# Layered network with narrow, banded and masked attention, GLU and experts

A Trainium2 kernel in raw Bass, and a series of changes to it. Each change is traced through the code, then its result is given.

`program` loads activations, context and weights into SBUF over the sync queue, then runs `narrow_stage`, `norm_stage`, two passes of `wide_stage` and `glu_stage`, a second `narrow_stage` with a mask, and `expert_stage`. Each stage opens its tensors in an `ExitStack`, so its buffers are released when the stage ends and later stages use the space again. Inside a stage each compute engine that takes part runs its own `Fori` loop; a narrow stage makes 16 trips and handles two sequences per trip in buffers indexed by `u`. Counting semaphores such as `stats_ready` and `rstd_ready` order the engines, with thresholds computed from the trip index. `Chain` numbers tagged instructions on `dve_chain` or `pool_chain`, so that an engine can wait for its own earlier results.

## The inputs

The reference program's inputs, by name, type and shape:

~~~text
x: float32 [32, 128, 128]
ctx_1024: float32 [32, 128, 128]
mask_Bx1xSxS2_ik0: int32 [32, 1, 128, 128]
L0_xattn_Wqkv: float32 [384, 128]
L0_xattn_Wout: float32 [128, 128]
L0_xattn_b_out: float32 [128]
L0_xattn_Wgate: float32 [128, 128]
L0_xattn_b_gate: float32 [128]
L0_xattn_gamma: float32 [128]
L0_xattn_beta: float32 [128]
L0_ffn_wqkv: float32 [2, 128, 1536]
L0_ffn_q_scale: float32 [2, 64]
L0_ffn_k_scale: float32 [2, 64]
L0_ffn_wo: float32 [2, 512, 128]
L0_ffn_ln_g: float32 [2, 128]
L0_ffn_ln_b: float32 [2, 128]
L0_ffn_w1: float32 [2, 128, 682]
L0_ffn_b1: float32 [2, 682]
L0_ffn_w2: float32 [2, 341, 128]
L0_ffn_b2: float32 [2, 128]
L1_xattn_Wq: float32 [128, 128]
L1_xattn_bq: float32 [128]
L1_xattn_Wk: float32 [128, 128]
L1_xattn_bk: float32 [128]
L1_xattn_Wv: float32 [128, 128]
L1_xattn_bv: float32 [128]
L1_xattn_Wo: float32 [128, 128]
L1_xattn_bo: float32 [128]
L1_ffn_gate_w: float32 [128, 8]
L1_ffn_gate_b: float32 [8]
L1_ffn_sw1: float32 [128, 128]
L1_ffn_sb1: float32 [128]
L1_ffn_sw2: float32 [128, 128]
L1_ffn_sb2: float32 [128]
L1_ffn_w1: float32 [8, 128, 128]
L1_ffn_b1: float32 [8, 128]
L1_ffn_w2: float32 [8, 128, 128]
L1_ffn_b2: float32 [8, 128]
~~~

## The kernel

This version passes the check below. Parts that the changes do not touch are left out, as marked.

~~~python
from contextlib import ExitStack
import concourse.bass as bass
import numpy as np
from concourse import mybir
F32 = mybir.dt.float32
BF16 = mybir.dt.bfloat16
I32 = mybir.dt.int32
U32 = mybir.dt.uint32
ALU = mybir.AluOpType
ACT = mybir.ActivationFunctionType
AX = mybir.AxisListType
P = 128
NSEQ = 32
PAIRS = NSEQ // 2
GROUP = 4
STEPS = NSEQ // GROUP // 2
NH, ND = 16, 8
WH, WD = 8, 64
SLOT = 64
LAYERS = 2
HID = 341
CHUNKS = [(0, 128), (128, 128), (256, HID - 256)]
EXPERTS = 8
EPS = 1e-5
MASKED = -1e9
CF = {}
# ... lines 27 to 31 left out
CF_COLS = _at
CB = {}
# ... lines 34 to 37 left out
CB_COLS = _at
def settle(eng, passed):
    eng.sem_inc(passed, 1)
class Chain:
    def __init__(self, eng, sem, step, per_step):
        self.eng, self.sem, self.base, self.per_step, self.n = eng, sem, step * per_step, per_step, 0
    def tag(self, ins):
        ins.then_inc(self.sem, 1)
        self.n += 1
    def wait(self):
        self.eng.wait_ge(self.sem, self.base + self.n)
    def end(self):
        assert self.n == self.per_step, (self.n, self.per_step)
def slot_head(slot):
    return 8 * (slot // 8) + 2 * (slot % 4) + slot % 8 // 4
def narrow_stage(nc, g, first):
    tag = "n1_" if first else "n2_"
    with ExitStack() as ctx:
        def sb(name, shape, dt):
            return ctx.enter_context(nc.sbuf_tensor(tag + name, shape, dt))
        def ps(name, shape, dt):
            return ctx.enter_context(nc.psum_tensor(tag + name, shape, dt))
        def sem(name):
            return ctx.enter_context(nc.semaphore(tag + name))
# ... lines 62 to 70 left out
        rstd = sb("rstd", [P, 4], F32)
        minus_half = g["minus_half"]
        xn = [sb(f"xn{u}", [P, P], F32) for u in range(2)]
        z_in = [sb(f"z_in{u}", [P, 2, P], F32) for u in range(2)]
        xT = [sb(f"xT{u}", [P, 2, P], F32) for u in range(2)]
        rot = [sb(f"rot{u}", [P, 2 * P], F32) for u in range(2)]
        rot_b = [sb(f"rot_b{u}", [P, 2 * P], F32) for u in range(2)]
        rest = [sb(f"rest{u}", [P, 2 * P], F32) for u in range(2)]
        rest2 = [sb(f"rest2{u}", [P, 2 * P], F32) for u in range(2)]
        stack = [sb(f"stack{u}", [P, 2, NH, SLOT], BF16) for u in range(2)]
# ... lines 81 to 135 left out
        def heads(ap, n=4):
            return ap.unsqueeze(1).broadcast_to([P, n, P])
        block = ctx.enter_context(nc.Block())
        @block.vector
        def _(dve):
            with dve.Fori(0, PAIRS) as it:
                ch = Chain(dve, dve_chain, it, 19 if first else 14)
                for u in range(2):
                    if not first:
                        xb = x_all[:, 2 * it + u, :]
                        ch.tag(dve.tensor_tensor(xb, xb, z_all[:, 2 * it + u, :], ALU.add))
                if not first:
                    ch.wait()
                    settle(dve, g["passed"])
                for u in range(2):
                    last = dve.bn_stats(stats[:, u, 0, :], x_all[:, 2 * it + u, :])
                    if first:
                        last = dve.bn_stats(stats[:, u, 1, :], ctx_all[:, 2 * it + u, :])
                ch.tag(last)
                ch.wait()
                settle(dve, g["passed"])
                for u in range(2):
                    last = dve.bn_aggr(mv[:, u, 0, :], stats[:, u, 0, :])
                    if first:
                        last = dve.bn_aggr(mv[:, u, 1, :], stats[:, u, 1, :])
                last.then_inc(stats_ready, 1)
                if not first:
                    for u in range(2):
                        ch.tag(dve.tensor_scalar(neg_mask[u][:, :], g["mask"][:, 2 * it + u, :], 0.0, MASKED,
# ... lines 165 to 169 left out
                    for u in range(2):
                        dve.tensor_scalar(q_scale[u][:, :], row_max[u][:, :], 0.0, float(ND) ** -0.5,
                                          ALU.is_equal, ALU.mult).then_inc(mask_ready, 1)
                dve.wait_ge(rstd_ready, it * (2 if first else 1) + 1)
                if first:
                    for u in range(2):
                        ch.tag(dve.tensor_scalar(xn[u][:, :], x_all[:, 2 * it + u, :], mv[:, u, 0, 0:1],
                                                 rstd[:, 2 * u:2 * u + 1], ALU.subtract, ALU.mult))
                    for u in range(2):
                        dve.tensor_scalar(z_in[u][:, 1, :], ctx_all[:, 2 * it + u, :], mv[:, u, 1, 0:1],
                                          rstd[:, 2 * u + 1:2 * u + 2], ALU.subtract,
                                          ALU.mult).then_inc(ctx_ready, 1)
                    ch.wait()
# ... lines 183 to 188 left out
                    for u in range(2):
                        last = dve.bn_aggr(mv[:, u, 0, :], stats[:, u, 0, :])
                    last.then_inc(stats_ready, 1)
                    dve.wait_ge(rstd_ready, it * 2 + 2)
                    for u in range(2):
                        dve.tensor_scalar(z_in[u][:, 0, :], xn[u][:, :], mv[:, u, 0, 0:1],
                                          rstd[:, 2 * u:2 * u + 1], ALU.subtract, ALU.mult).then_inc(z_ready, 1)
                else:
                    for u in range(2):
                        dve.tensor_scalar(z_in[u][:, 0, :], x_all[:, 2 * it + u, :], mv[:, u, 0, 0:1],
                                          rstd[:, 2 * u:2 * u + 1], ALU.subtract, ALU.mult).then_inc(z_ready, 1)
                for u in range(2):
                    dve.wait_ge(qkv_ready, it * 2 + u + 1)
                    qk = misc[u][:, 0:2 * P]
                    if first:
                        ch.tag(dve.tensor_tensor(rot[u][:, :], qk, cf[:, CF["rope_c"]], ALU.mult))
                        ch.tag(dve.tensor_tensor(
                            rot_b[u][:, :].rearrange("p (h t r) -> p h t r", t=2, r=4),
                            qk.rearrange("p (h t r) -> p h t r", t=2, r=4)[:, :, ::-1, :],
                            cf[:, CF["rope_s"]].rearrange("p (h t r) -> p h t r", t=2, r=4), ALU.mult))
                        ch.wait()
                        dve.tensor_tensor(rot[u][:, :], rot[u][:, :], rot_b[u][:, :],
                                          ALU.add).then_inc(rot_ready, 1)
                    else:
                        dve.wait_ge(mask_ready, it * 2 + 2)
                        dve.tensor_scalar(rot[u][:, 0:P], qk[:, 0:P], q_scale[u][:, 0:1], None, ALU.mult)
# ... lines 215 to 239 left out
                    dve.wait_ge(o_ready, it * 2 + u + 1)
                    o = obank[u][:, :].rearrange("p (h r) -> p h r", r=32)
                    ch.tag(dve.reciprocal(rsum[u][:, :], o[:, :, ND]))
                    ch.wait()
                    dve.tensor_tensor(att[u][:, :].rearrange("p (h r) -> p h r", r=ND), o[:, :, 0:ND],
                                      rsum[u][:, :].unsqueeze(2).broadcast_to([P, NH, ND]),
                                      ALU.mult).then_inc(att_ready, 1)
                for u in range(2):
                    xb = x_all[:, 2 * it + u, :]
                    if first:
                        dve.wait_ge(gate_ready, it * 2 + u + 1)
                        ch.tag(dve.tensor_tensor(mix[u][:, 0, :], misc[u][:, 256:384], xn[u][:, :], ALU.subtract))
                        ch.wait()
                        ch.tag(dve.scalar_tensor_tensor(out=mix[u][:, 1, :], in0=gate[u][:, :], scalar=1.0,
                                                        in1=mix[u][:, 0, :], op0=ALU.add, op1=ALU.mult))
                        ch.wait()
                        dve.scalar_tensor_tensor(out=mix[u][:, 2, :], in0=mix[u][:, 1, :], scalar=0.5,
                                                 in1=xn[u][:, :], op0=ALU.mult, op1=ALU.add).then_inc(g["mixed"], 1)
                        dve.wait_ge(g["mixed"], it * 2 + u + 1)
                        last = dve.tensor_tensor(xb, xb, mix[u][:, 2, :], ALU.add)
                    else:
                        dve.wait_ge(ao_ready, it * 2 + u + 1)
                        last = dve.tensor_tensor(xb, xb, misc[u][:, P:2 * P], ALU.add)
                ch.tag(last)
                ch.end()
        @block.gpsimd
        def _(pool):
            pairs = lambda buf: buf[:, 0:4].rearrange("p (u s) -> p u s", u=2)
            for u in range(2):
                pool.memset(stack[u][:, :, :, :], 0.0)
                pool.memset(vaug[u][:, :, :], 0.0).then_inc(pool_chain, 1)
            pool.wait_ge(pool_chain, 2)
            for u in range(2):
                pool.memset(vaug[u][:, :, ND:ND + 1], 1.0).then_inc(pool_chain, 1)
            pool.wait_ge(pool_chain, 4)
            with pool.Fori(0, PAIRS) as it:
                ch = Chain(pool, pool_chain, it, 10 if first else 9)
                ch.base = ch.base + 4
                for n in range(2 if first else 1):
                    pool.wait_ge(stats_ready, it * (2 if first else 1) + n + 1)
                    settle(pool, g["passed"])
                    of = slice(0, 2 if first else 1)
                    ch.tag(pool.tensor_scalar(pairs(var_eps)[:, :, of], mv[:, :, of, 1], EPS, 1.0,
                                              ALU.add, ALU.mult))
                    ch.wait()
                    pool.tensor_tensor(pairs(rstd)[:, :, of], pairs(var_eps)[:, :, of], pairs(minus_half)[:, :, of],
                                       ALU.pow).then_inc(rstd_ready, 1)
                for u in range(2):
                    pool.wait_ge(rot_ready, it * 2 + u + 1)
                    settle(pool, g["passed"])
                    def cast(out, src):
                        return pool.tensor_scalar(out, src, 1.0, 0.0, ALU.mult, ALU.add)
                    def slots(which, a, b, step=1):
                        v = stack[u][:, which, :, 0:6 * ND].rearrange("p h (s r) -> p h s r", r=ND)
                        return v[:, :, a:b:step, :]
                    def part(buf, which, n):
                        v = buf[u][:, which * P:(which + 1) * P].rearrange("p (h r) -> p h r", r=ND)
                        return v.unsqueeze(2).broadcast_to([P, NH, n, ND])
                    both = lambda s: stack[u][:, :, :, s * ND:(s + 1) * ND]
                    whole = lambda buf: buf[u][:, :].rearrange("p (a h r) -> p a h r", a=2, r=ND)
                    cast(slots(0, 0, 3), part(rot, 0, 3))
                    cast(slots(1, 0, 4, 3), part(rot, 1, 2))
                    ch.tag(cast(slots(1, 5, 6), part(rot, 1, 1)))
                    ch.wait()
                    ch.tag(pool.tensor_tensor(whole(rest), whole(rot), both(0), ALU.subtract))
                    ch.wait()
                    settle(pool, g["passed"])
                    cast(slots(0, 3, 5), part(rest, 0, 2))
                    ch.tag(cast(slots(1, 1, 5, 3), part(rest, 1, 2)))
                    ch.wait()
                    ch.tag(pool.tensor_tensor(whole(rest2), whole(rest), both(4), ALU.subtract))
                    ch.wait()
                    settle(pool, g["passed"])
                    cast(slots(0, 5, 6), part(rest2, 0, 1))
                    cast(slots(1, 2, 3), part(rest2, 1, 1)).then_inc(split_ready, 1)
                ch.end()
        @block.scalar
        def _(act):
            with act.Fori(0, PAIRS) as it:
                if not first:
                    for u in range(2):
                        act.activation(z_in[u][:, 1, :], ctx_all[:, 2 * it + u, :], ACT.Copy).then_inc(ctx_ready, 1)
                for u in range(2):
                    act.wait_ge(zT_ready, it * 2 + u + 1)
                    zT = misc[u][:, 0:2 * P]
                    out = xT[u][:, :, :].rearrange("p s t -> p (s t)")
                    if first:
                        act.activation(out, zT, ACT.Identity, scale=g["cols"][:, 0:1],
                                       bias=g["cols"][:, 1:2]).then_inc(xT_ready, 1)
                    else:
                        act.activation(neg_maskT[u][:, :], misc[u][:, 448:512].bitcast(BF16), ACT.Copy)
                        act.activation(out, zT, ACT.Copy).then_inc(xT_ready, 1)
# ... lines 332 to 348 left out
                for u in range(2):
                    act.wait_ge(attT_psum, it * 2 + u + 1)
                    act.activation(attT[u][:, :], misc[u][:, 0:P], ACT.Copy).then_inc(attT_ready, 1)
                if first:
                    for u in range(2):
                        act.wait_ge(ao_ready, it * 2 + u + 1)
# ... lines 355 to 361 left out
        def _(pe):
            def stack_pair(u, h):
                rows = slice(SLOT * (h % 2), SLOT * (h % 2) + SLOT)
                return qT[u][rows, h // 2, :], kT[u][rows, h // 2, :]
            with pe.Fori(0, PAIRS) as it:
                for u in range(2):
                    pe.wait_ge(z_ready, it * 2 + u + 1)
                    pe.wait_ge(ctx_ready, it * 2 + u + 1)
                    if not first:
                        pe.wait_ge(mask_ready, it * 2 + u + 1)
                        pe.transpose(misc[u][:, 448:512].bitcast(BF16), neg_mask[u][:, :], identb)
                    pe.transpose(misc[u][:, 0:P], z_in[u][:, 0, :], ident)
                    pe.transpose(misc[u][:, P:2 * P], z_in[u][:, 1, :], ident).then_inc(zT_ready, 1)
                for u in range(2):
                    pe.wait_ge(xT_ready, it * 2 + u + 1)
                    for into, which, at in ((misc[u][:, 0:P], 0, 0), (misc[u][:, P:2 * P], 1, P),
                                            (obank[u][:, 0:P], 1, 2 * P)):
                        if not first:
                            pe.matmul(into, ones_row[0:1, :], g["row_n2"][0:1, at:at + P], start=True, stop=False)
                        last = pe.matmul(into, xT[u][:, which, :], wqkv[:, at:at + P], start=first, stop=True)
                    last.then_inc(qkv_ready, 1)
                for u in range(2):
# ... lines 384 to 391 left out
                for c in range(2):
                    for u in range(2):
                        if c == 0:
                            pe.wait_ge(qT_ready, it * 2 + u + 1)
                            pe.wait_ge(kT_ready, it * 2 + u + 1)
                        else:
                            pe.wait_ge(max_done, it * 4 + u + 1)
                        for half in range(2):
                            if not first:
                                pe.matmul(tile[u][:, 512 * half:512 * half + 512], identb, heads(neg_mask[u][:, :]),
                                          start=True, stop=False, skip_group_check=True)
                        for j in range(8):
                            slot = 4 * (j % 2) + j // 2
                            q, k = stack_pair(u, slot_head(8 * c + slot))
                            last = pe.matmul(tile[u][:, P * slot:P * (slot + 1)], q, k, start=first, stop=True,
                                             skip_group_check=True)
                        last.then_inc(scores_ready, 1)
# ... lines 409 to 412 left out
                def shifted_scores(u, c):
                    for half in range(2):
                        bank = tile[u][:, 512 * half:512 * half + 512]
                        if first:
                            for t in range(3):
                                pe.matmul(bank, identb, heads(bias3[:, t, :]), start=(t == 0), stop=False,
                                          skip_group_check=True)
                        else:
                            pe.matmul(bank, identb, heads(neg_maskT[u][:, :]), start=True, stop=False,
                                      skip_group_check=True)
# ... lines 423 to 431 left out
                def values(u, c):
                    for h in range(8 * c, 8 * c + 8):
                        row = 32 * (h % 4)
                        slot = 8 * c + 4 * (h % 2) + h % 8 // 2
                        last = pe.matmul(obank[u][row:row + 32, P * (h // 4):P * (h // 4) + P], vaug[u][:, h, :],
                                         prob[u][:, slot, :], start=True, stop=True)
                    return last
                for u in range(2):
                    pe.wait_ge(shiftT_ready, it * 2 + u + 1)
# ... lines 441 to 457 left out
                for u in range(2):
                    pe.wait_ge(attT_ready, it * 2 + u + 1)
                    if first:
                        pe.matmul(misc[u][:, 2 * P:3 * P], ones_row[0:1, :], g["row_n1"][0:1, 0:P],
                                  start=True, stop=False)
                        pe.matmul(misc[u][:, 2 * P:3 * P], attT[u][:, :], wout, start=False, stop=True)
                        pe.matmul(misc[u][:, P:2 * P], wout, attT[u][:, :], start=True,
                                  stop=True).then_inc(ao_ready, 1)
                    else:
                        pe.matmul(misc[u][:, P:2 * P], ones_row[0:1, :], g["row_n2"][0:1, 3 * P:4 * P],
                                  start=True, stop=False)
                        pe.matmul(misc[u][:, P:2 * P], attT[u][:, :], wout, start=False,
                                  stop=True).then_inc(ao_ready, 1)
                if first:
                    for u in range(2):
                        pe.wait_ge(aoT_ready, it * 2 + u + 1)
# ... lines 474 to 477 left out
def norm_stage(nc, g):
    N = 2 * GROUP
    with ExitStack() as ctx:
        stats = ctx.enter_context(nc.sbuf_tensor("nz_stats", [P, N, 6], F32))
        mv = ctx.enter_context(nc.sbuf_tensor("nz_mv", [P, N, 2], F32))
        var_eps = ctx.enter_context(nc.sbuf_tensor("nz_var_eps", [P, N], F32))
        rstd = ctx.enter_context(nc.sbuf_tensor("nz_rstd", [P, N], F32))
        stats_ready = ctx.enter_context(nc.semaphore("nz_stats_ready"))
        rstd_ready = ctx.enter_context(nc.semaphore("nz_rstd_ready"))
        dve_chain = ctx.enter_context(nc.semaphore("nz_dve_chain"))
        pool_chain = ctx.enter_context(nc.semaphore("nz_pool_chain"))
        block = ctx.enter_context(nc.Block())
        @block.vector
        def _(dve):
            with dve.Fori(0, NSEQ // N) as it:
                ch = Chain(dve, dve_chain, it, 1)
                for n in range(N):
                    last = dve.bn_stats(stats[:, n, :], g["x"][:, N * it + n, :])
                ch.tag(last)
                ch.wait()
                settle(dve, g["passed"])
                for n in range(N):
                    last = dve.bn_aggr(mv[:, n, :], stats[:, n, :])
                last.then_inc(stats_ready, 1)
                dve.wait_ge(rstd_ready, it + 1)
                for n in range(N):
                    dve.tensor_scalar(g["z"][:, N * it + n, :], g["x"][:, N * it + n, :], mv[:, n, 0:1],
                                      rstd[:, n:n + 1], ALU.subtract, ALU.mult)
                ch.end()
        @block.gpsimd
        def _(pool):
            with pool.Fori(0, NSEQ // N) as it:
                ch = Chain(pool, pool_chain, it, 1)
                pool.wait_ge(stats_ready, it + 1)
                settle(pool, g["passed"])
                ch.tag(pool.tensor_scalar(var_eps[:, :], mv[:, :, 1], EPS, 1.0, ALU.add, ALU.mult))
                ch.wait()
                pool.tensor_tensor(rstd[:, :], var_eps[:, :], g["minus_half"][:, 0:N], ALU.pow).then_inc(rstd_ready, 1)
                ch.end()
WIDE_SEMS = ["wqkv_loaded", "wo_loaded", "gain_loaded", "tables_ready", "dve_chain", "pool_chain", "zc_ready",
# ... lines 518 to 521 left out
def wide_stage(nc, g, layer, s):
    with ExitStack() as ctx:
        def sb(name, shape, dt):
            return ctx.enter_context(nc.sbuf_tensor("w_" + name, shape, dt))
        def ps(name, shape, dt):
            return ctx.enter_context(nc.psum_tensor("w_" + name, shape, dt))
# ... lines 528 to 531 left out
        IN = WH * WD
# ... lines 533 to 562 left out
        def _(sp):
            one = bass.ds(layer, 1)
            sp.dma_start(wqkv[:, :], g["d_wqkv"][one, :, :].rearrange("a p n -> p (a n)")).then_inc(
                s["wqkv_loaded"], 16)
            sp.dma_start(wo[:, :, :], g["d_wo"][one, :, :].rearrange("a (c p) n -> p (a c) n", p=P)).then_inc(
                s["wo_loaded"], 16)
            for k, name in enumerate(("d_qs", "d_ks")):
                sp.dma_start(qk_gain[:, k, :], g[name][one, :].broadcast_to([P, WD])).then_inc(s["gain_loaded"], 16)
# ... lines 571 to 637 left out
        def _(pool):
            for u in range(2):
                pool.memset(values1[u][:, :, WD:WD + 1], 1.0).then_inc(s["edges_ready"], 1)
            pool.wait_ge(s["tables_ready"], layer + 1)
            settle(pool, g["passed"])
            with pool.Fori(0, PAIRS) as it:
                n = n0 + it
                ch = Chain(pool, s["pool_chain"], n, 2)
                for u in range(2):
                    pool.wait_ge(s["raw_ready"], n * 2 + u + 1)
                    for a in range(2):
                        for t in range(2):
                            half = lambda buf, t: buf[u][:, a * IN:(a + 1) * IN].rearrange(
                                "p (h t r) -> p h t r", h=WH, t=2)[:, :, t, :]
                            table = rot_s[:, a, t * WD // 2:(t + 1) * WD // 2].unsqueeze(1).broadcast_to(
                                [P, WH, WD // 2])
                            last = pool.tensor_tensor(half(half_turn, t), half(raw, 1 - t), table, ALU.mult)
                    last.then_inc(s["half_turn_ready"], 1)
                    pool.wait_ge(s["norm2_ready"], n * 2 + u + 1)
                    settle(pool, g["passed"])
                    ch.tag(pool.tensor_scalar(clipped[u][:, :], norm2[u][:, :], 1e-24, 1.0, ALU.max, ALU.mult))
                    ch.wait()
                    pool.tensor_tensor(inv_norm[u][:, :], clipped[u][:, :], g["minus_half"][:, 0:2 * WH],
                                       ALU.pow).then_inc(s["inv_norm_ready"], 1)
                ch.end()
# ... lines 663 to 714 left out
                def pair(u, h):
                    rows = slice(WD * (h % 2), WD * (h % 2) + WD)
                    return qkT[u][rows, h // 2, :], qkT[u][rows, WH // 2 + h // 2, :]
                def shared(ap):
                    return ap.unsqueeze(1).broadcast_to([P, 4, P])
# ... lines 720 to 772 left out
GLU_SEMS = ["before_ready", "w1_loaded", "w2_loaded", "b1_loaded", "b2_loaded", "ln_loaded", "first_row_zero",
            "dve_chain", "pool_chain", "stats_ready", "rstd_ready", "hn_ready", "lin_ready", "gel_ready",
            "gated_ready", "y_ready", "turn_ready", "hT_ready", "gate_ready"]
def glu_stage(nc, g, layer, s):
    with ExitStack() as ctx:
        def sb(name, shape, dt):
            return ctx.enter_context(nc.sbuf_tensor("m_" + name, shape, dt))
        def ps(name, shape, dt):
            return ctx.enter_context(nc.psum_tensor("m_" + name, shape, dt))
        z_all, cf, ones_row = g["z"], g["cf"], g["ones_row"]
        ident = cf[:, CF["ident"]]
        N = GROUP * P
# ... lines 785 to 805 left out
        def _(sp):
            one = bass.ds(layer, 1)
            for k in range(4):
                seqs = slice(NSEQ // 4 * k, NSEQ // 4 * (k + 1))
                sp.dma_start(before[1:P, seqs, :], z_all[0:P - 1, seqs, WD:P]).then_inc(s["before_ready"], 16)
            sp.dma_start(w1[:, :], g["d_w1"][one, :, :].rearrange("a p n -> p (a n)")).then_inc(s["w1_loaded"], 16)
            for c, (at, n) in enumerate(CHUNKS):
                sp.dma_start(w2[0:n, c, :], g["d_w2"][one, at:at + n, :].rearrange("a p n -> p (a n)")).then_inc(
                    s["w2_loaded"], 16)
                for a in range(2):
                    sp.dma_start(b1[0:n, a, c:c + 1],
                                 g["d_b1"][one, a * HID + at:a * HID + at + n].rearrange("a p -> p a")).then_inc(
                        s["b1_loaded"], 16)
            sp.dma_start(b2[0:1, :], g["d_b2"][one, :]).then_inc(s["b2_loaded"], 16)
            sp.dma_start(ln[:, 0:1], g["d_ln_g"][one, :].rearrange("a p -> p a")).then_inc(s["ln_loaded"], 16)
            sp.dma_start(ln[:, 1:2], g["d_ln_b"][one, :].rearrange("a p -> p a")).then_inc(s["ln_loaded"], 16)
# ... lines 822 to 864 left out
        def _(pool):
            pool.memset(before[0:1, :, :], 0.0).then_inc(s["first_row_zero"], 1)
            with pool.Fori(0, STEPS) as it:
                n = n0 + it
                ch = Chain(pool, s["pool_chain"], n, 2)
                for u in range(2):
                    pool.wait_ge(s["stats_ready"], n * 2 + u + 1)
                    settle(pool, g["passed"])
                    ch.tag(pool.tensor_scalar(var_eps[u][:, :], mv[u][:, :, 1], EPS, 1.0, ALU.add, ALU.mult))
                    ch.wait()
                    pool.tensor_tensor(rstd[u][:, :], var_eps[u][:, :], g["minus_half"][:, 0:GROUP],
                                       ALU.pow).then_inc(s["rstd_ready"], 1)
                ch.end()
        @block.scalar
        def _(act):
            act.wait_ge(s["ln_loaded"], 32 * layer + 32)
            act.wait_ge(s["b1_loaded"], 96 * layer + 96)
            settle(act, g["passed"])
            with act.Fori(0, STEPS) as it:
                n = n0 + it
                for u in range(2):
                    act.wait_ge(s["turn_ready"], n * 2 + u + 1)
                    act.activation(hT[u][:, :], turn[u][:, :], ACT.Identity, scale=ln[:, 0:1],
                                   bias=ln[:, 1:2]).then_inc(s["hT_ready"], 1)
                for i in range(6):
                    c, rows = i % 3, CHUNKS[i % 3][1]
                    act.wait_ge(s["gate_ready"], n * 6 + i + 1)
                    if i >= 2:
                        act.wait_ge(s["gated_ready"], n * 6 + i - 1)
                    act.activation(gel[i % 2][0:rows, :], gate[i % 2][0:rows, :], ACT.Gelu,
                                   bias=b1[0:rows, 1, c:c + 1]).then_inc(s["gel_ready"], 1)
# ... lines 896 to 928 left out
def expert_stage(nc, g, out):
    with ExitStack() as ctx:
        def sb(name, shape, dt):
            return ctx.enter_context(nc.sbuf_tensor("x_" + name, shape, dt))
        def ps(name, shape, dt):
            return ctx.enter_context(nc.psum_tensor("x_" + name, shape, dt))
        def sem(name):
            return ctx.enter_context(nc.semaphore("x_" + name))
        x_all, cf, ones_row = g["x"], g["cf"], g["ones_row"]
        ident, iota = cf[:, CF["ident"]], cf[:, CF["iota"]]
        N = GROUP * P
        E, ALL = EXPERTS, EXPERTS + 1
# ... lines 941 to 973 left out
        def _(dve):
            dve.sem_inc(y_used, 3)
            dve.wait_ge(shared_one, 2)
            with dve.Fori(0, STEPS) as it:
                ch = Chain(dve, dve_chain, it, 18)
                for u in range(2):
# ... lines 980 to 984 left out
                    for j in range(GROUP):
                        last = dve.bn_aggr(mv[u][:, j, :], stats[u][:, j, :])
                    last.then_inc(stats_ready, 1)
                for u in range(2):
                    dve.wait_ge(rstd_ready, it * 2 + u + 1)
                    for j in range(GROUP):
                        last = dve.tensor_scalar(zn[u][:, j, :], x_all[:, 2 * GROUP * it + (GROUP * u + j), :],
                                                 mv[u][:, j, 0:1], rstd[u][:, j:j + 1], ALU.subtract, ALU.mult)
                    last.then_inc(zn_ready, 1)
                for u in range(2):
# ... lines 995 to 1031 left out
                for u in range(2):
                    dve.wait_ge(acc_free[u], 16 * it + 16)
                    for e in range(ALL):
# ... lines 1035 to 1038 left out
                        if e < E:
                            for j in range(GROUP):
                                before = x_all[:, 2 * GROUP * it + GROUP * u + j, :] if e == 0 else acc[u][:, j, :]
                                last = dve.scalar_tensor_tensor(out=acc[u][:, j, :], in0=y[k % 3][:, j, :],
                                                                scalar=weight[u][:, j, e:e + 1], in1=before,
                                                                op0=ALU.mult, op1=ALU.add)
                        else:
                            last = dve.tensor_tensor(acc[u][:, :, :], y[k % 3][:, :, :], acc[u][:, :, :], ALU.add)
                        last.then_inc(y_used, 1)
                ch.end()
        @block.gpsimd
        def _(pool):
            for u in range(2):
                pool.memset(weight[u][:, :, E:ALL], 1.0).then_inc(shared_one, 1)
            with pool.Fori(0, STEPS) as it:
                ch = Chain(pool, pool_chain, it, 2)
                for u in range(2):
                    pool.wait_ge(stats_ready, it * 2 + u + 1)
                    settle(pool, g["passed"])
                    ch.tag(pool.tensor_scalar(var_eps[u][:, :], mv[u][:, :, 1], EPS, 1.0, ALU.add, ALU.mult))
                    ch.wait()
                    pool.tensor_tensor(rstd[u][:, :], var_eps[u][:, :], g["minus_half"][:, 0:GROUP],
                                       ALU.pow).then_inc(rstd_ready, 1)
                ch.end()
        @block.sync
        def _(sp):
            for u in range(2):
                sp.sem_inc(acc_free[u], 16)
            with sp.Fori(0, STEPS) as it:
                for u in range(2):
                    sp.wait_ge(y_used, it * 2 * ALL + ALL * (u + 1) + 3)
                    sp.dma_start(out[bass.ds(2 * GROUP * it + GROUP * u, GROUP), :, :].rearrange("b t d -> t b d"),
                                 acc[u][:, :, :]).then_inc(acc_free[u], 16)
            for u in range(2):
                sp.wait_ge(acc_free[u], 16 * STEPS + 16)
        @block.scalar
        def _(act):
            with act.Fori(0, STEPS) as it:
                for u in range(2):
                    act.wait_ge(turn_ready, it * 2 + u + 1)
                    act.activation(zT[u][:, :], turn[u][:, :], ACT.Copy).then_inc(zT_ready, 1)
                for u in range(2):
                    act.wait_ge(less_ready, it * 2 + u + 1)
                    act.activation(raised[u][:, :, :], less[u][:, :, :], ACT.Exp).then_inc(raised_ready, 1)
                for u in range(2):
                    for e in range(ALL):
                        k = ALL * u + e
                        act.wait_ge(hid_ready, it * 2 * ALL + k + 1)
                        act.activation(hg[k % 3][:, :], hid[k % 3][:, :], ACT.Gelu,
                                       bias=b1[:, e:e + 1]).then_inc(hg_ready, 1)
                        if e == E - 3:
                            act.wait_ge(weightT_psum, it * 2 + u + 1)
                            act.activation(weightT[u][:, :], turn[u][0:ALL, :], ACT.Copy).then_inc(weightT_ready, 1)
# ... lines 1092 to 1107 left out
                def hidden(k):
                    pe.matmul(hid[k % 3][:, :], w1[:, k % ALL, :], zT[k // ALL][:, :], start=True,
                              stop=True).then_inc(hid_ready, 1)
# ... lines 1111 to 1134 left out
def program(nc, d, out):
    with ExitStack() as ctx:
        def sb(name, shape, dt=F32):
            return ctx.enter_context(nc.sbuf_tensor(name, shape, dt))
        def sem(name):
            return ctx.enter_context(nc.semaphore(name))
        g = {
            "x": sb("x_all", [P, NSEQ, P]), "z": sb("z_all", [P, NSEQ, P]), "ctx": sb("ctx_all", [P, NSEQ, P]),
            "cf": sb("consts_f32", [P, CF_COLS]), "cb": sb("consts_bf16", [P, CB_COLS], BF16),
            "ones_row": sb("ones_row", [1, P]), "minus_half": sb("minus_half", [P, 16]),
            "w_n1": sb("w_n1", [P, 5 * P]), "w_n2": sb("w_n2", [P, 4 * P]),
            "row_n1": sb("row_n1", [1, 2 * P]), "row_n2": sb("row_n2", [1, 4 * P]), "cols": sb("cols", [P, 3]),
            "e_w1": sb("e_w1", [P, EXPERTS + 1, P]), "e_w2": sb("e_w2", [P, EXPERTS + 1, P]),
            "e_b1": sb("e_b1", [P, EXPERTS + 1]), "e_b2": sb("e_b2", [EXPERTS + 1, P]),
            "e_gate_w": sb("e_gate_w", [P, EXPERTS]), "e_gate_b": sb("e_gate_b", [1, EXPERTS]),
            "mixed": sem("mixed"), "passed": sem("passed"),
            "d_wqkv": d["L0_ffn_wqkv"], "d_wo": d["L0_ffn_wo"], "d_qs": d["L0_ffn_q_scale"],
            "d_ks": d["L0_ffn_k_scale"], "d_w1": d["L0_ffn_w1"], "d_w2": d["L0_ffn_w2"], "d_b1": d["L0_ffn_b1"],
            "d_b2": d["L0_ffn_b2"], "d_ln_g": d["L0_ffn_ln_g"], "d_ln_b": d["L0_ffn_ln_b"],
        }
        loaded, set_up = sem("loaded"), sem("set_up")
        wide = {n: sem(n) for n in WIDE_SEMS}
        glu = {n: sem("m_" + n) for n in GLU_SEMS}
        with nc.Block() as block:
            @block.sync
            def _(sp):
                n = 0
                def load(dst, src):
                    nonlocal n
                    sp.dma_start(dst, src).then_inc(loaded, 16)
                    n += 16
                col = lambda name: d[name].rearrange("(p a) -> p a", a=1)
                row = lambda name: d[name].rearrange("(a p) -> a p", a=1)
                for k in range(4):
                    seqs = slice(NSEQ // 4 * k, NSEQ // 4 * (k + 1))
                    load(g["x"][:, seqs, :], d["x"][seqs, :, :].rearrange("b t d -> t b d"))
                    load(g["ctx"][:, seqs, :], d["ctx_1024"][seqs, :, :].rearrange("b t d -> t b d"))
                load(g["cf"][:, :], d["consts_f32"])
                load(g["cb"][:, :], d["consts_bf16"])
                load(g["w_n1"][:, 0:3 * P], d["L0_xattn_WqkvT"])
                load(g["w_n1"][:, 3 * P:4 * P], d["L0_xattn_WoutT"])
                load(g["w_n1"][:, 4 * P:5 * P], d["L0_xattn_WgateT"])
                load(g["row_n1"][0:1, 0:P], row("L0_xattn_b_out"))
                load(g["row_n1"][0:1, P:2 * P], row("L0_xattn_b_gate"))
                for k, name in enumerate(("L0_xattn_gamma", "L0_xattn_beta", "L0_xattn_b_out")):
                    load(g["cols"][:, k:k + 1], col(name))
                for k, name in enumerate("qkvo"):
                    load(g["w_n2"][:, k * P:(k + 1) * P], d[f"L1_xattn_W{name}T"])
                    load(g["row_n2"][0:1, k * P:(k + 1) * P], row(f"L1_xattn_b{name}"))
                load(g["e_w1"][:, 0:EXPERTS, :], d["L1_ffn_w1"].rearrange("e d f -> d e f"))
                load(g["e_w1"][:, EXPERTS, :], d["L1_ffn_sw1"])
                load(g["e_w2"][:, 0:EXPERTS, :], d["L1_ffn_w2"].rearrange("e d f -> d e f"))
                load(g["e_w2"][:, EXPERTS, :], d["L1_ffn_sw2"])
                load(g["e_b1"][:, 0:EXPERTS], d["L1_ffn_b1T"])
                load(g["e_b1"][:, EXPERTS:EXPERTS + 1], col("L1_ffn_sb1"))
                load(g["e_b2"][0:EXPERTS, :], d["L1_ffn_b2"])
                load(g["e_b2"][EXPERTS:EXPERTS + 1, :], row("L1_ffn_sb2"))
                load(g["e_gate_w"][:, :], d["L1_ffn_gate_w"])
                load(g["e_gate_b"][0:1, :], row("L1_ffn_gate_b"))
                sp.wait_ge(loaded, n)
            @block.gpsimd
            def _(pool):
                pool.memset(g["ones_row"][:, :], 1.0).then_inc(set_up, 1)
                pool.memset(g["minus_half"][:, :], -0.5).then_inc(set_up, 1)
                pool.wait_ge(set_up, 2)
        narrow_stage(nc, g, True)
        norm_stage(nc, g)
        with nc.Fori(0, LAYERS) as layer:
            wide_stage(nc, g, layer, wide)
            glu_stage(nc, g, layer, glu)
        with nc.sbuf_tensor("mask_all", [P, NSEQ, P], I32) as mask_all, nc.semaphore("mask_loaded") as mask_loaded:
            g["mask"] = mask_all
            with nc.Block() as block:
                @block.sync
                def _(sp):
                    for k in range(4):
                        seqs = slice(NSEQ // 4 * k, NSEQ // 4 * (k + 1))
                        sp.dma_start(mask_all[:, seqs, :], d["mask"][seqs, 0, :, :].rearrange("b q k -> q b k")
                                     ).then_inc(mask_loaded, 16)
                    sp.wait_ge(mask_loaded, 64)
            narrow_stage(nc, g, False)
        expert_stage(nc, g, out)
def constants():
    import ml_dtypes
    f = np.float32
    cf = np.zeros((P, CF_COLS), f)
    cb = np.zeros((P, CB_COLS), ml_dtypes.bfloat16)
    cf[:, CF["ident"]] = np.eye(P)
    cb[:, CB["ident"]] = np.eye(P)
    t = np.arange(P, dtype=f)
    half = ND // 2
    freqs = t[:, None] * (f(1) / f(10000) ** (np.arange(0, ND, 2, dtype=f) / f(ND)))[None, :]
    c, s = np.cos(freqs).astype(f), np.sin(freqs).astype(f)
    c, s = np.tile(np.concatenate([c, c], 1), (1, NH)), np.tile(np.concatenate([-s, s], 1), (1, NH))
    cf[:, CF["rope_c"]] = np.concatenate([c * f(ND ** -0.5), c], 1)
    cf[:, CF["rope_s"]] = np.concatenate([s * f(ND ** -0.5), s], 1)
    idx = np.arange(0, WD, 2, dtype=f)
    freqs = t[:, None] * (f(1) / f(10000) ** (idx / f(WD)))[None, :]
    base = (idx + f(0.4 * WD)) / f(1.4 * WD)
    scale = base[None, :] ** ((t - P // 2) / f(32))[:, None]
    c, s = np.cos(freqs).astype(f), np.sin(freqs).astype(f)
    both = lambda a, b: np.concatenate([a, b], 1)
    cf[:, CF["xpos_c"]] = both(both(c * scale, c * scale) * f(8), both(c / scale, c / scale))
    cf[:, CF["xpos_s"]] = both(both(-s * scale, s * scale) * f(8), both(-s / scale, s / scale))
    cf[:, CF["iota"]] = np.arange(EXPERTS)
    dist = np.abs(t[None, :] - t[:, None])
    rest = (np.exp(-dist * f(0.1)) - dist * f(0.05)).astype(f)
    for n in range(3):
        term = rest.astype(ml_dtypes.bfloat16)
        cb[:, CB["bias"].start + n * P:CB["bias"].start + (n + 1) * P] = term
        rest = rest - term.astype(f)
    i, j = np.arange(P)[:, None], np.arange(P)[None, :]
    band = np.where((i < j) | (i > j + 64), f(-1e30), f(0))
    cb[:, CB["band"]] = band
    cb[:, CB["band_t"]] = band.T
    for name, heads in (("pick_n", NH), ("pick_w", WH)):
        pick = np.zeros((P, heads, P), f)
        for h in range(heads):
            pick[[h, heads + h], h, :] = 1
        cb[:, CB[name]] = pick.reshape(P, heads * P)
    return cf, cb
def kernel(**inputs):
    from concourse import bacc
    from concourse.bass_utils import run_bass_kernel_spmd
    arrays = {}
    for name, a in inputs.items():
        a = np.asarray(a)
        if name == "L0_xattn_Wqkv" or name in ("L0_xattn_Wout", "L0_xattn_Wgate") or \
                name.startswith("L1_xattn_W") or name == "L1_ffn_b1":
            name, a = name + "T", a.T
        if name.startswith("mask"):
            name = "mask"
        arrays[name] = np.ascontiguousarray(a)
    arrays["consts_f32"], arrays["consts_bf16"] = constants()
    nc = bacc.Bacc("TRN2", target_bir_lowering=False, num_devices=1)
    d = {name: nc.dram_tensor(f"in_{name}", a.shape, mybir.dt.from_np(a.dtype), kind="ExternalInput").ap()
         for name, a in arrays.items()}
    out = nc.dram_tensor("out", (NSEQ, P, P), F32, kind="ExternalOutput").ap()
    program(nc, d, out)
    result = run_bass_kernel_spmd(nc, [{f"in_{name}": a for name, a in arrays.items()}], core_ids=[0])
    return result.results[0]["out"]
~~~

## The check

Each version is built for the chip and then run in the instruction-level simulator with its race detector on. The run must end, and the outputs must be finite and agree with the reference within bounds. A version can fail by a data race (a PSUM bank conflict among them), a semaphore race, a deadlock, NaN or inf, wrong values, a read of memory that it has not written, or a refusal by the build. The simulator fills memory that was never written with NaN and refuses most reads of bytes that still belong to an earlier tile.

## Change 1, to the kernel above

~~~diff
--- before.py
+++ after.py
@@ -1240,11 +1240,11 @@
     dist = np.abs(t[None, :] - t[:, None])
     rest = (np.exp(-dist * f(0.1)) - dist * f(0.05)).astype(f)
     for n in range(3):
-        term = rest.astype(ml_dtypes.bfloat16)
+        term = (rest.view(np.uint32) & np.uint32(0xFFFF0000)).view(f)
         cb[:, CB["bias"].start + n * P:CB["bias"].start + (n + 1) * P] = term
-        rest = rest - term.astype(f)
+        rest = rest - term
     i, j = np.arange(P)[:, None], np.arange(P)[None, :]
-    band = np.where((i < j) | (i > j + 64), f(-1e30), f(0))
+    band = np.where((i < j) | (i > j + 64), f(-2.0 ** 100), f(0))
     cb[:, CB["band"]] = band
     cb[:, CB["band_t"]] = band.T
     for name, heads in (("pick_n", NH), ("pick_w", WH)):
~~~

The change builds the three bias terms in `constants()` by clearing the low 16 bits instead of rounding to bfloat16, and fills the band with -2^100 in place of -1e30. Two things are to be checked: whether the three truncated terms, stored in `cb`, still sum to `rest` closely enough, and whether the new fill in `band` and `band_t` stays finite and still masks every excluded score.

`rest` is a float32 array, and the mask `0xFFFF0000` keeps the sign, the exponent and the top 7 fraction bits. That is exactly what a bfloat16 holds, so storing `term` into the bfloat16 array `cb` rounds nothing. `rest - term` removes the leading 8 of 24 significant bits and is exact in float32. At most 16 bits remain, then at most 8, and the third term takes those whole. The three terms sum to `rest` exactly, and `shifted_scores` adds them with three `identb` matmuls into one PSUM bank.

`f(-2.0 ** 100)` has a zero fraction and an exponent far below the limit of 127 that float32 and bfloat16 share, so the fill is finite and stored without rounding. One float32 unit at that size is 2^77, so an ordinary score added to it disappears. The condition `(i < j) | (i > j + 64)` never holds at i = j, so every row of `band` and of `band_t` keeps an open entry. That entry exceeds the fill by about 2^100, and the exponential of such a gap is 0.

Verdict: it passes the check.

Result: the version passed the check.

## Change 2, to the kernel above

~~~diff
--- before.py
+++ after.py
@@ -264,7 +264,6 @@
                 ch.end()
         @block.gpsimd
         def _(pool):
-            pairs = lambda buf: buf[:, 0:4].rearrange("p (u s) -> p u s", u=2)
             for u in range(2):
                 pool.memset(stack[u][:, :, :, :], 0.0)
                 pool.memset(vaug[u][:, :, :], 0.0).then_inc(pool_chain, 1)
@@ -278,11 +277,10 @@
                 for n in range(2 if first else 1):
                     pool.wait_ge(stats_ready, it * (2 if first else 1) + n + 1)
                     settle(pool, g["passed"])
-                    of = slice(0, 2 if first else 1)
-                    ch.tag(pool.tensor_scalar(pairs(var_eps)[:, :, of], mv[:, :, of, 1], EPS, 1.0,
+                    ch.tag(pool.tensor_scalar(var_eps[:, :], mv[:, :, :, 1].rearrange("p a b -> p (a b)"), EPS, 1.0,
                                               ALU.add, ALU.mult))
                     ch.wait()
-                    pool.tensor_tensor(pairs(rstd)[:, :, of], pairs(var_eps)[:, :, of], pairs(minus_half)[:, :, of],
+                    pool.tensor_tensor(rstd[:, :], var_eps[:, :], minus_half[:, 0:4],
                                        ALU.pow).then_inc(rstd_ready, 1)
                 for u in range(2):
                     pool.wait_ge(rot_ready, it * 2 + u + 1)
~~~

The change drops the `pairs` helper in `narrow_stage` and has the gpsimd engine compute `var_eps` and `rstd` over all four columns each time. Two things are to be checked: whether the second round's write of all of `rstd` is ordered after the vector engine's reads of its context columns, and whether every `mv` entry read has been written when `first` is false.

With `first` true, the vector engine waits for `rstd_ready` at `it * 2 + 1`, scales `xn` with columns 0 and 2 of `rstd` and `z_in[u][:, 1, :]` with columns 1 and 3, and later issues the `bn_aggr` pair that raises `stats_ready` to `it * 2 + 2`. Gpsimd rewrites `rstd` only after that count. The Trainium skill's page on the TensorE states that VectorE's queue is strict FIFO, so the counting instruction stands behind the four reads. This place holds.

With `first` false, the `bn_aggr` loop writes `mv[:, 0, 0, :]` and `mv[:, 1, 0, :]`; the line for `mv[:, u, 1, :]` sits under `if first`. On trip 0 the second of them raises `stats_ready` to 1, and gpsimd passes its wait. Its `tensor_scalar` then reads `mv[:, :, :, 1]`, four variances where two exist. The `n2_` tensors were allocated after `glu_stage` released its `m_` tensors, so the other two words are an earlier tile's bytes, and the simulator refuses the read. A chip would not be harmed, because this call scales only with `rstd[:, 2 * u:2 * u + 1]`.

Verdict: it reads memory that it has not written, or goes out of bounds.

Result: the version read memory that it had not written, or went out of bounds.

~~~text
RuntimeError: Attempt to read data for sbuf tensor n2_mv (id: 157) accessed memory that's potentially conflicting with
  - m_hn1 (line 777, 
~~~

## Change 3, to the kernel above

~~~diff
--- before.py
+++ after.py
@@ -278,11 +278,10 @@
                 for n in range(2 if first else 1):
                     pool.wait_ge(stats_ready, it * (2 if first else 1) + n + 1)
                     settle(pool, g["passed"])
-                    of = slice(0, 2 if first else 1)
-                    ch.tag(pool.tensor_scalar(pairs(var_eps)[:, :, of], mv[:, :, of, 1], EPS, 1.0,
+                    ch.tag(pool.tensor_scalar(var_eps[:, :], mv[:, :, :, 1].rearrange("p a b -> p (a b)"), EPS, 1.0,
                                               ALU.add, ALU.mult))
                     ch.wait()
-                    pool.tensor_tensor(pairs(rstd)[:, :, of], pairs(var_eps)[:, :, of], pairs(minus_half)[:, :, of],
+                    pool.tensor_tensor(rstd[:, :], var_eps[:, :], minus_half[:, 0:4],
                                        ALU.pow).then_inc(rstd_ready, 1)
                 for u in range(2):
                     pool.wait_ge(rot_ready, it * 2 + u + 1)
~~~

The change replaces the sliced operands of the two gpsimd instructions for `var_eps` and `rstd` in `narrow_stage` with full four-column ones, leaving `pairs` defined. Two things are to be checked: whether `bn_aggr` has filled every `mv` variance that the widened `tensor_scalar` reads in both calls of the stage, and whether rewriting `rstd` in full cannot overlap a vector-engine read of it.

`bn_aggr` fills `mv[:, u, 0, :]` in both calls and `mv[:, u, 1, :]` only under `if first`. With `first` true, four aggregates precede the first `stats_ready` increment of a trip, so both rounds find four written variances. With `first` false, two aggregates precede it. On trip 0 gpsimd passes `pool.wait_ge(stats_ready, ...)` at 1, and the widened `tensor_scalar` reads `mv[:, :, :, 1]`, which includes `mv[:, 0, 1, 1]` and `mv[:, 1, 1, 1]`. The second call's `mv` was allocated after `glu_stage` had released its `m_` buffers, so those words are an earlier tile's bytes and the simulator refuses the read.

The rewrite of `rstd` is no second fault. With `first` true, the scalings that read columns 1 and 3 stand ahead of the `bn_aggr` pair that releases round two, in a queue that is strict FIFO. With `first` false, the refused `tensor_scalar` comes before the first `ALU.pow` that would write `rstd`. A chip would suffer no damage: that call uses columns 0 and 2 alone, through `rstd[:, 2 * u:2 * u + 1]`.

Verdict: it reads memory that it has not written, or goes out of bounds.

Result: the version read memory that it had not written, or went out of bounds.

~~~text
RuntimeError: Attempt to read data for sbuf tensor n2_mv (id: 157) accessed memory that's potentially conflicting with
  - m_hn1 (line 778, 
~~~

## Change 4, on top of change 1

~~~diff
--- before.py
+++ after.py
@@ -1170,7 +1170,7 @@
                     load(g["x"][:, seqs, :], d["x"][seqs, :, :].rearrange("b t d -> t b d"))
                     load(g["ctx"][:, seqs, :], d["ctx_1024"][seqs, :, :].rearrange("b t d -> t b d"))
                 load(g["cf"][:, :], d["consts_f32"])
-                load(g["cb"][:, :], d["consts_bf16"])
+                load(g["cb"][:, :], d["consts_bf16"].bitcast(BF16))
                 load(g["w_n1"][:, 0:3 * P], d["L0_xattn_WqkvT"])
                 load(g["w_n1"][:, 3 * P:4 * P], d["L0_xattn_WoutT"])
                 load(g["w_n1"][:, 4 * P:5 * P], d["L0_xattn_WgateT"])
@@ -1215,10 +1215,9 @@
             narrow_stage(nc, g, False)
         expert_stage(nc, g, out)
 def constants():
-    import ml_dtypes
     f = np.float32
     cf = np.zeros((P, CF_COLS), f)
-    cb = np.zeros((P, CB_COLS), ml_dtypes.bfloat16)
+    cb = np.zeros((P, CB_COLS), f)
     cf[:, CF["ident"]] = np.eye(P)
     cb[:, CB["ident"]] = np.eye(P)
     t = np.arange(P, dtype=f)
@@ -1252,7 +1251,7 @@
         for h in range(heads):
             pick[[h, heads + h], h, :] = 1
         cb[:, CB[name]] = pick.reshape(P, heads * P)
-    return cf, cb
+    return cf, (cb.view(np.uint32) >> 16).astype(np.uint16)
 def kernel(**inputs):
     from concourse import bacc
     from concourse.bass_utils import run_bass_kernel_spmd
~~~

The change builds `cb` in float32, returns the upper 16 bits of each word as uint16, and bitcasts that DRAM tensor to bfloat16 at the load. Two things are to be checked: whether every value stored in `cb` has zero low 16 bits, so that the shift loses nothing, and whether the bitcast source matches `g["cb"]` in shape and dtype, so that the sync DMA casts nothing.

Four kinds of value enter `cb`. The identity and the `pick` tables hold 0 and 1, and 1.0 is 0x3F800000. The bias terms were masked with `0xFFFF0000` in the version it starts from. The band holds 0 and -2^100, whose biased exponent is 227 and whose word is 0xF1800000. Every word ends in 16 zero bits, so `>> 16` drops nothing, and the remaining half is the bfloat16 pattern of the same number. `ml_dtypes` has no remaining use in `constants`, so its import can go.

`mybir.dt.from_np(a.dtype)` declares the DRAM tensor with 128 rows of `CB_COLS` elements of uint16. The view `bitcast(BF16)` exchanges one two-byte type for another, so the shape stays equal to that of `g["cb"]`, which is `[P, CB_COLS]` in `BF16`. The Trainium skill's DMA page ties casts to gpsimd; here both sides carry `BF16`, so the sync queue copies bits unchanged, and `g["cb"]` receives the intended numbers.

Verdict: it passes the check.

Result: the version passed the check.
